# A change to a kernel

A Trainium2 kernel in raw Bass for eight cores. Each change is traced through the code before it is run; then its result is given, and at the end why.

## The inputs

From the reference program:

~~~python
kernel_name = 'mk_macaron_d1_jaxref_1024_81f2fd'
~~~

The reference program's inputs, by name, type and shape, before any split over the cores:

~~~text
L0_attn_hidden_states: float32 [8, 2048, 1024]
L0_attn_Wq: float32 [1024, 1024]
L0_attn_Wk: float32 [1024, 1024]
L0_attn_Wv: float32 [1024, 1024]
L0_attn_Wg1: float32 [128, 1024]
L0_attn_Wg2: float32 [1024, 128]
L0_attn_g_norm_weight: float32 [1024]
L0_attn_Wo: float32 [1024, 1024]
L0_ffn_q_w: float32 [1024, 1024]
L0_ffn_k_w: float32 [1024, 1024]
L0_ffn_v_w: float32 [64, 1024, 128]
L0_ffn_o_w: float32 [64, 128, 1024]
L0_ffn_sel_v_w: float32 [64, 1024]
L0_ffn_sel_o_w: float32 [64, 1024]
L0_ffn_route_scale: float32 [1]
~~~

## The kernel

This version passes the check below. Parts that the changes do not touch are left out, as marked.

~~~python
import contextlib
import numpy as np
import concourse.bass as bass
import concourse.mybir as mybir
from concourse.bass_utils import run_bass_kernel_spmd
F32 = mybir.dt.float32
BF16 = mybir.dt.bfloat16
AF = mybir.ActivationFunctionType
ALU = mybir.AluOpType
AX = mybir.AxisListType
T = 2048
D = 1024
H = 8
E = 8
NT = 16
ND = 8
NCH = 16
EPS_LN = 1e-5
# ... lines 19 to 27 left out
    def on(self, instruction):
        instruction.then_inc(self.handle, self.step)
        self.n += 1
        return self.n
class Engine:
# ... lines 33 to 35 left out
    def wait_ge(self, signal, count):
        if count > self.past.get(id(signal), 0):
            self.past[id(signal)] = count
            self.e.wait_ge(signal.handle, count * signal.step)
    def wait_bank(self, freed, bank):
        if bank in freed:
# ... lines 42 to 51 stand in the diff
    "sc_ps", "ptm", "kt_ps", "ktt", "oc_ps", "st_ps", "spb", "gb", "og", "gnws",
# ... lines 53 to 59 stand in the diff
        self.groups = {}
    def add(self, name, pieces):
        first = len(self.all)
        for source, dest in pieces:
            self.all.append((source, dest))
        self.groups[name] = (first, len(self.all))
    def last(self, name):
        return self.groups[name][1]
def head_slices(din_t, dst, dst0, h):
    out = []
    for g in range(2):
        v = din_t.ap().rearrange("p (c j) -> p c j", c=ND)
        out.append((v[:, g * 4:(g + 1) * 4, h * 128:(h + 1) * 128],
                    dst[:, dst0 + g * 512:dst0 + (g + 1) * 512].rearrange("p (c j) -> p c j", c=4)))
    return out
# ... lines 75 to 97 stand in the diff
            ahead = [("k", h + 1, g) for g in range(4)] + [("q", h + 1, g) for g in range(3)]
            close = [("q", h + 1, 3)]
    out = [("o", n - 1, j) for j in range(8)] if n > 0 else []
    if not ahead:
        held = [("o", n - 2, j) for j in range(5, 8)] if n > NSL - 4 else []
        placed = list(zip((0, 1, 3), held)) + list(zip((6, 8, 10, 12, 14), out))
    else:
        lead, rest = ahead[:6], ahead[6:]
        groups = list(lead)
        for j in range(max(len(out), len(rest))):
            groups += out[j:j + 1] + rest[j:j + 1]
        groups += close
        placed = [(k * 16 // len(groups), group) for k, group in enumerate(groups)]
    if n > 0:
        early = [p for p in placed if p[0] < 2]
        middle = [p for p in placed if 2 <= p[0] < 4]
        late = [p for p in placed if p[0] >= 4]
        placed = early + [(2, ("den", n - 1))] + middle + [(4, ("ctx", n - 1))] + late
    return placed
def final_groups():
    for j in range(5, 8):
        yield ("o", NSL - 2, j)
    yield ("den", NSL - 1)
    yield ("ctx", NSL - 1)
    for j in range(8):
# ... lines 123 to 131 stand in the diff
def build_program():
    nc = bass.Bass("TRN2", target_bir_lowering=False)
    din = {}
    def inp(name, shape, dtype=F32):
        din[name] = nc.dram_tensor(name, list(shape), dtype, kind="ExternalInput")
# ... lines 137 to 145 left out
    gsc = nc.dram_tensor("gsc", [2 * 64, T], BF16)
# ... lines 147 to 152 left out
    with stk:
        X = sb("X", 128, NT * D, F32)
        XN = sb("XN", 128, ND * T, BF16)
        ARN = sb("ARN", 128, 16384, BF16)
# ... lines 157 to 160 left out
        QH = sb("QH", 128, T, BF16)
        KH = sb("KH", 128, T, BF16)
        VH = sb("VH", 128, T, BF16)
        U1 = sb("U1", 128, T, F32)
        EXPT = sb("EXPT", 128, 1024, BF16)
        CTXH = sb("CTXH", 128, 1024, BF16)
        GTM = sb("GTM", 128, NT * 64, F32)
        GOTM = sb("GOTM", 128, NT * 64, BF16)
        GFMH = sb("GFMH", 128, 1024, BF16)
        SCR = sb("SCR", 128, 512, F32)
        SC2 = sb("SC2", 128, 512, F32)
        LNS = sb("LNS", 128, 64, F32)
        IDT = sb("IDT", 128, 128, BF16)
        TRIU = sb("TRIU", 128, 128, BF16)
        ONESB = sb("ONESB", 128, 128, BF16)
        ONESF = sb("ONESF", 128, 128, F32)
        VACC = sb("VACC", 128, 256, F32)
        CTXN = sb("CTXN", 128, 512, BF16)
        ROUTE = sb("ROUTE", 128, 1, F32)
        GNW = sb("GNW", 128, ND, F32)
        PSP = psr("psp", 128, 2048, F32)
        PSB = [PSP[:, i * 512:(i + 1) * 512] for i in range(4)] + [
            psr("psb4", 128, 512, F32)[:, :], psr("psb5", 128, 512, F32)[:, :]]
        PBB = [psr(f"pbb{i}", 128, 1024, BF16) for i in range(2)]
        G1 = KH
# ... lines 186 to 195 stand in the diff
         S.sc_ps, S.ptm, S.kt_ps, S.ktt, S.oc_ps, S.st_ps, S.spb, S.gb, S.og, S.gnws,
# ... lines 197 to 205 stand in the diff
            slot = (idx % 4) * 2048
            if kind < 2:
                src = din[("wk_t", "wq_t")[kind]]
                return (head_slices(src, WA, slot, 2 * hp) + head_slices(src, WA, slot + 1024, 2 * hp + 1))
            src = din["wv_t"].ap().rearrange("p (c j) -> p c j", c=ND)
# ... lines 211 to 226 left out
        def slot_loads(f, n):
            h, q4 = n // 4, n % 4
# ... lines 229 to 235 left out
            elif q4 < 3:
                if h + 2 < H:
                    out.append((("fv0", "fv1")[q4 - 1], f, h + 2))
                elif f == 0 and h + 1 == H:
                    out += [("gw", 2 * q4 - 2), ("gw", 2 * q4 - 1)]
            elif h + 1 < H:
                out.append(("fo0", f, h + 1))
# ... lines 243 to 254 stand in the diff
                contents["fv1", f, h] = value_pieces(f, h)[8:]
                contents["fo0", f, h] = output_pieces(f, h)[:8]
                contents["fo1", f, h] = output_pieces(f, h)[8:]
        for idx in range(12):
            contents["gw", idx] = gla_weights(idx)
# ... lines 260 to 263 left out
        P = Pieces()
# ... lines 265 to 274 left out
        BANK = bank_numbers()
        def FH(f, h):
            return f * H + h
        def FHQ(f, h, q4):
            return (f * H + h) * 4 + q4
# ... lines 280 to 305 left out
        BA = PSB[0:2]
        BSC = PSB[2:4]
        BO = PSB[4:6]
        BKT = PBB[0]
        BST = PBB[1][:, :].bitcast(F32)
# ... lines 311 to 317 stand in the diff
        DEN = (SCR, SC2)
        BS = PSB[4:6]
        BCTX = (PBB[0][:, :].bitcast(F32), PBB[1][:, :].bitcast(F32))
        def KHB(h):
# ... lines 322 to 338 stand in the diff
            gp = Engine(e)
            def cast_piece(p):
                gp.wait_ge(S.stg[p % 2], p // 2 + 1)
                S.cast.on(gp.e.tensor_copy(P.all[p][1], STG[:, (p % 2) * 512:(p % 2 + 1) * 512]))
            def cast(name):
                for p in range(*P.groups[name]):
                    cast_piece(p)
            def wait_free(name):
                kind = name[0] if isinstance(name, tuple) else name
                if kind == "fv0":
                    h = name[2] - 2
                    if h == 0:
                        gp.wait_ge(S.v_ps, (FH(name[1], 0) * NT + NT) * 2)
                    else:
                        gp.wait_ge(S.o_ps, FHQ(name[1], h - 1, 3) * 8 + 8)
                elif kind == "fo0":
                    gp.wait_ge(S.v_ps, (FH(name[1], name[2]) * NT + NT) * 2)
                elif kind == "qk":
                    gp.wait_ge(S.qk_ps, FH(name[1], name[2]) * 8)
                elif kind == "wg1":
                    gp.wait_ge(S.qk_ps, H * 8)
                elif kind == "gw":
                    gp.wait_ge(S.v_ps, H * 32)
                elif kind == "wo0":
                    gp.wait_ge(S.o_ps, FHQ(0, 6, 3) * 8 + 8)
            def add_exponentials(f, n, t2):
                r = SL(f, n) * NT + t2
                acc = DEN[n % 2][:, 0:512]
# ... lines 367 to 372 stand in the diff
                    S.den.on(gp.e.tensor_tensor(acc, acc, ES(r), ALU.add))
            for f in range(2):
                if f == 1:
                    gp.wait_ge(S.vp_ps, NU * 2)
                    cast(("fv0", 1, 0))
# ... lines 378 to 385 stand in the diff
                else:
                    for name in early[0]:
                        cast(name)
                for n in range(NSL):
# ... lines 390 to 400 left out
                if f == 0:
                    cast("wo1")
                    for idx in range(4, 12):
                        hp, kind = (idx - 4) // 3, (idx - 4) % 3
                        gp.wait_ge((S.kp_ps, S.qp_ps, S.vp_ps)[kind], (hp * 4 + 4) * 2)
                        cast(("gw", idx))
        def pe_program(e):
            pe = Engine(e)
# ... lines 409 to 449 stand in the diff
                pe.wait_ge(S.cast, P.last(("fv1", f, h)))
                pe.wait_bank(freed, b)
                for dc in range(ND):
                    last = mm(PSB[b], XN[:, dc * T + i * 128:dc * T + (i + 1) * 128],
                              w[:, dc * 1024 + eg * 512:dc * 1024 + (eg + 1) * 512], dc == 0, dc == ND - 1)
                S.v_ps.on(last)
# ... lines 456 to 462 stand in the diff
                    last = pe.e.transpose(PSB[b].bitcast(BF16)[0:64, tl * 128:(tl + 1) * 128],
                                          GOTM[:, i * 64:(i + 1) * 64], IDT[:, :])
                S.gt_ps.on(last)
# ... lines 466 to 471 stand in the diff
                freed[b] = (S.lden, SL(f, n) + 1)
            def output_group(f, n, j):
                b = BANK["o", n, j]
# ... lines 475 to 477 left out
                pe.wait_ge(S.cast, P.last(("fo1", f, n // 4)))
# ... lines 479 to 484 left out
            def group(f, g):
                if g[0] == "sel":
                    select_gates(f, g[1])
                elif g[0] in ("q", "k"):
                    head_group(f, "qk".index(g[0]), g[1], g[2])
                elif g[0] == "v":
                    expert_group(f, g[1], g[2], g[3])
                elif g[0] == "gt":
                    gate_transposes(f, g[1])
                elif g[0] == "den":
                    denominators(f, g[1])
                elif g[0] == "o":
                    output_group(f, g[1], g[2])
# ... lines 498 to 505 stand in the diff
                freed[4 + r % 2] = (S.es, f * NSL * NT + r + 1)
            def context(f, r):
                n, t2 = r // NT, r % NT
                h = n // 4
                pe.wait_ge(S.es, f * NSL * NT + r + 1)
                pe.wait_ge(S.vh, FH(f, h) * NT + t2 + 1)
                if t2 == 0:
                    pe.wait_bank(freed, ("t", n % 2))
                last = mm(BCTX[n % 2], VHB(h)[:, t2 * 128:(t2 + 1) * 128], ES(r), t2 == 0, t2 == NT - 1)
                if t2 == NT - 1:
# ... lines 516 to 523 stand in the diff
                    placed = slot_groups(n)
                    for t2 in range(NT):
                        r = n * NT + t2
                        if r + 2 < NSL * NT:
# ... lines 528 to 534 left out
            def key_group(u, z):
                hp, q4 = u // 4, u % 4
                pe.wait_ge(S.cast, P.last(("gw", hp * 3)))
# ... lines 538 to 544 left out
            def query_group(u, z):
                hp, q4 = u // 4, u % 4
                pe.wait_ge(S.cast, P.last(("gw", hp * 3 + 1)))
# ... lines 548 to 554 left out
            def value_group(u, g):
                hp, q4 = u // 4, u % 4
                pe.wait_ge(S.cast, P.last(("gw", hp * 3 + 2)))
# ... lines 558 to 566 left out
            def gate_group(u, z):
                hp, q4 = u // 4, u % 4
                h = 2 * hp + z
                pe.wait_ge(S.cast, P.last("wg2"))
                pe.wait_ge(S.g1_ev, q4 + 1)
# ... lines 572 to 592 left out
            def chunk(u, j):
                first = u % 4 == 0 and j == 0
                c = slice(j * 128, (j + 1) * 128)
                for z in range(2):
# ... lines 597 to 602 left out
                    if not first:
                        pe.wait_ge(S.spb, u * 4 + j)
# ... lines 605 to 626 left out
            def output_job(i, dh):
                n = i * 2 + dh
                pe.wait_ge(S.og, UZ(12 + i // 4, 1) + 1)
                pe.wait_ge(S.cast, P.last("wo1"))
                pe.wait_bank(freed, n % 4)
                for hh in range(H):
                    last = mm(PSB[n % 4], ARN[:, hh * T + i * 128:hh * T + (i + 1) * 128],
                              WB[:, hh * 1024 + dh * 512:hh * 1024 + (dh + 1) * 512], hh == 0, hh == H - 1)
                S.wo_ps.on(last)
# ... lines 636 to 643 stand in the diff
                                  XN[:, dc * T + g * 512:dc * T + (g + 1) * 512], dc == 0, dc == ND - 1)
                    S.g1_ps.on(last)
                    freed[g % 2] = (S.g1_ev, g + 1)
# ... lines 647 to 674 left out
                for i in range(NT):
                    if i == 4:
# ... lines 677 to 731 stand in the diff
                        act.wait_ge(S.s_ps, r + 1)
                        if t2 >= 4:
                            act.wait_ge(S.den, SL(f, n) * 15 + max(1, t2 - 4))
                        else:
                            act.wait_ge(S.den, SL(f, n - 1) * 15 + t2 + 12)
# ... lines 737 to 743 stand in the diff
                for z in range(2):
                    act.wait_ge(S.kp_ps, UZ(u, z) + 1)
                    act.wait_ge(S.kcp, UZ(u - 1, z) + 1)
                    act.wait_ge(S.ksc, UZ(u - 1, z) + 1)
                    S.ke.on(act.e.activation(KF(z), BA[z], AF.Exp))
# ... lines 749 to 754 left out
            def inverse(q4):
                act.wait_ge(S.iv, q4 + 1)
                S.ivl.on(act.e.activation(INV[:, q4 * 4:(q4 + 1) * 4], INV[:, q4 * 4:(q4 + 1) * 4], AF.Ln))
                act.wait_ge(S.ivl, q4 + 1)
                S.inv.on(act.e.activation(INV[:, q4 * 4:(q4 + 1) * 4], INV[:, q4 * 4:(q4 + 1) * 4],
                                          AF.Exp, scale=-0.5))
            def queries(u):
                for z in range(2):
# ... lines 763 to 768 stand in the diff
                    if u + 1 < NU:
                        front(u + 1)
                    if u >= 13:
                        inverse(u - 13)
                    if u + 1 < NU:
                        queries(u + 1)
                    for z in range(2):
                        act.wait_ge(S.gp_ps, UZ(u, z) + 1)
                        act.wait_ge(S.og, UZ(u - 1, z) + 1)
                        S.gb.on(act.e.activation(GB[z][:, 0:512], BA[z], AF.Silu))
                    for z in range(2):
                        act.wait_ge(S.oc_ps, UZ(u, z) + 1)
                        act.wait_ge(S.og, UZ(u, z) + 1)
# ... lines 782 to 797 stand in the diff
                act.wait_ge(S.o_ev, FHQ(1, H - 1, q4) * 8 + tl * 2 + 2)
                S.y_out.on(act.e.dma_start(y.ap()[:, i * D:(i + 1) * D], X[:, i * D:(i + 1) * D]))
            act.wait_ge(S.y_out, NT)
# ... lines 801 to 853 stand in the diff
                dve.wait_ge(S.g_f, S.g_f.on(v.tensor_tensor(w, m1, m2, ALU.add)))
# ... lines 855 to 877 stand in the diff
                S.gt_ev.on(v.tensor_copy(GFMH[0:64, (g % 2) * 512:(g % 2 + 1) * 512],
                                         PSB[BANK["gt", g]].bitcast(BF16)[0:64, 0:512]))
            def evict_head(f, wi, h, g):
# ... lines 881 to 894 stand in the diff
                        dve.wait_ge(S.v_ps, (FH(f, h) * NT + i) * 2 + eg + 1)
                        part = PSB[BANK["v", h, i, eg]][:, step * 128:(step + 1) * 128]
                        gcol = GTM[:, i * 64 + h * 8 + x:i * 64 + h * 8 + x + 1]
                        if step == 0:
                            S.vacc.on(v.tensor_scalar(vacc[eg], part, gcol, None, ALU.mult))
                        else:
                            dve.wait_ge(S.vacc, n + 2 * step + eg - 1)
                            S.vacc.on(v.scalar_tensor_tensor(vacc[eg], part, gcol, vacc[eg], ALU.mult, ALU.add))
                dve.wait_ge(S.vacc, n + 8)
                S.vh.on(v.tensor_tensor(VHB(h)[:, i * 128:(i + 1) * 128], vacc[0], vacc[1], ALU.add))
            def gated_context(f, n):
                m = SL(f, n)
                dve.wait_ge(S.rden, m + 1)
                dve.wait_ge(S.ctx_ps, m + 1)
# ... lines 909 to 911 left out
                dve.wait_ge(S.gbc, m + 1)
                dve.wait_ge(S.o_ps, m * 8)
                for tl in range(4):
                    c = slice(tl * 128, (tl + 1) * 128)
                    S.gctx.on(v.tensor_tensor(
                        GCTX.rearrange("p (x t) -> p x t", x=E)[:, :, c],
                        CTXN[:, c].rearrange("p (o t) -> p o t", o=1).to_broadcast([128, E, 128]),
                        GBC.rearrange("p (x t) -> p x t", x=E)[:, :, c], ALU.mult))
            def out_add(f, n, j):
                ti, dh = (n % 4) * 4 + j // 2, j % 2
                dve.wait_ge(S.o_ps, SL(f, n) * 8 + j + 1)
# ... lines 923 to 930 stand in the diff
                    value_tile(f, g[1], g[2])
                elif g[0] == "gt":
                    evict_gates(f, g[1])
                elif g[0] == "ctx":
                    gated_context(f, g[1])
# ... lines 936 to 943 stand in the diff
                for g in final_groups():
                    group(f, g)
# ... lines 946 to 965 left out
            def sum_squares(u):
                hp, q4 = u // 4, u % 4
# ... lines 968 to 974 left out
                if hp == 3:
                    dve.wait_ge(S.ssq, u + 1)
                    S.iv.on(v.tensor_scalar(INV[:, q4 * 4:(q4 + 1) * 4], ssq, 1.0 / D, EPS_GLA,
                                            ALU.mult, ALU.add))
            def output_add(i, dh):
                n = i * 2 + dh
                dve.wait_ge(S.wo_ps, n + 1)
                dve.wait_ge(S.inv, i // 4 + 1)
# ... lines 983 to 989 stand in the diff
                    S.g1_ev.on(v.tensor_copy(G1[:, g * 512:(g + 1) * 512], BA[g % 2]))
                for z in range(2):
# ... lines 992 to 996 left out
                for u in range(NU):
# ... lines 998 to 1019 left out
                    for z in range(2):
                        h = (u // 4) * 2 + z
                        o = ARN[:, h * T + (u % 4) * 512:h * T + (u % 4 + 1) * 512]
                        dve.wait_ge(S.oc_ps, UZ(u, z) + 1)
# ... lines 1024 to 1029 left out
                            evict_values(u + 1, g)
                for i in range(NT):
                    if i == 4:
# ... lines 1033 to 1043 stand in the diff
            def _(t):
                pe_program(t)
            @blk.vector
            def _(v):
                dve_program(v)
            @blk.scalar
            def _(s):
                act_program(s)
            @blk.gpsimd
            def _(g):
                pool_program(g)
            @blk.sync
            def _(s):
                sp_program(s)
    return nc
def _prep_host(inputs):
# ... lines 1060 to 1091 left out
    sel = np.concatenate([sv, so], axis=0).T
# ... lines 1093 to 1108 left out
~~~

## The check

Each version is built for the chip and then run in the instruction-level simulator with its race detector on. The run must end, and the outputs must be finite and agree with the reference within bounds. A version can fail by a data race, a semaphore race, a deadlock, NaN or inf, wrong values, a read of memory that it has not written, or a refusal by the build. The simulator fills memory that was never written with NaN and refuses most reads of bytes that still belong to an earlier tile. The race detector takes semaphore waits and drains, with what follows from them, as order. Queue order serves between TensorE's matmuls and transposes, except in the row-tile case below; on another engine it does not order a compute instruction's write after an earlier compute instruction's read, whatever the distance. It also counts as data races, when nothing orders them, two engines on one PSUM bank and 32-partition quadrant, reads included; two matmuls from different row tiles of one tiling mode into one bank and quadrant; and two Pool instructions in which different Q7 cores both read or both write the same 16 partitions, the cores being counted from each operand's start partition. A wait on an engine's compute instruction covers its earlier compute instructions. Most reads of SBUF or PSUM bytes last written under another tensor's name are refused, padding included.

## Change 1, to the kernel above

~~~diff
--- before.py
+++ after.py
@@ -42,10 +42,10 @@
             self.wait_ge(*freed[bank])
 COMPUTE_SIGNALS = (
     "cast",
-    "ln_var", "ln_veps", "ln_rstd", "ln_half", "ln_nmr", "ln_xst", "ln_tp", "ln_xn", "ln_act",
+    "ln_var", "ln_veps", "ln_lg", "ln_rstd", "ln_half", "ln_nmr", "ln_xst", "ln_tp", "ln_xn0", "ln_xn1",
     "sel_ps", "sig", "g_m1", "g_eq1", "g_mk", "g_m2", "g_f", "g_w1", "g_w2", "g_eq2", "g_e1", "g_e2",
-    "gate",
-    "gt_ps", "gt_ev", "qk_ps", "qk_ev", "v_ps", "vacc", "vh", "s_ps", "es", "ctx_ps",
+    "vgate", "ogate",
+    "gt_ps", "gt_ev", "qk_ps", "qk_ev", "qk0_ev", "v_ps", "vacc", "vh", "s_ps", "es", "ctx_ps",
     "den", "dn_ps", "lden", "rden", "cs", "gctx", "o_ps", "o_ev",
     "g1_ps", "g1_ev", "kp_ps", "qp_ps", "vp_ps", "gp_ps", "pq_ev", "vev",
     "ke", "kcp", "ksc", "kcy", "klz", "kiz", "qm",
@@ -53,7 +53,7 @@
     "sqb", "sq_ps", "ssq", "iv", "ivl", "inv",
     "wo_ps", "wo_add",
 )
-DMA_SIGNALS = ("const_in", "stg0", "stg1", "gsc0", "gsc1", "gbc", "y_out")
+DMA_SIGNALS = ("ident_in", "const_in", "stg0", "stg1", "gsc0", "gsc1", "gbc", "y_out")
 class Pieces:
     def __init__(self):
         self.all = []
@@ -75,23 +75,25 @@
 def columns(din_t, col0, ncols, dst, dst0):
     return [(din_t.ap()[:, col0 + i * 512:col0 + (i + 1) * 512],
              dst[:, dst0 + i * 512:dst0 + (i + 1) * 512]) for i in range(ncols // 512)]
-FSEL0 = 4096
 NSL = H * 4
-def prologue_groups():
-    for g in range(4):
-        yield ("sel", g)
-        yield ("k", 0, g)
-        yield ("q", 0, g)
-    for i in range(NT):
-        yield ("v", 0, i, 0)
-        yield ("v", 0, i, 1)
-        if i in (1, 3, 5, 7):
-            yield ("gt", i // 2)
+def prologue_groups(g):
+    return [("sel", g), ("k", 0, g), ("q", 0, g)]
 def slot_groups(n):
     h, q4 = n // 4, n % 4
+    if n == 0:
+        placed = []
+        for i in range(NT):
+            placed += [(i, ("v", 0, i, 0)), (i, ("v", 0, i, 1))]
+            if i in (1, 3, 5, 7):
+                placed.append((i, ("og", i // 2)))
+            if i in (2, 4, 6, 8):
+                placed.append((i, ("gt", i // 2 - 1)))
+        return placed
     ahead, close = [], []
     if h + 1 < H:
-        if q4 < 3:
+        if n in (1, 2):
+            ahead = [("v", 1, i, eg) for i in range(8 * n - 8, 8 * n) for eg in range(2)]
+        elif q4 < 3:
             ahead = [("v", h + 1, i, eg) for i in range((0, 5, 10)[q4], (5, 10, 16)[q4])
                      for eg in range(2)]
         else:
@@ -123,9 +125,9 @@
         yield ("o", NSL - 1, j)
 def bank_numbers():
     banks = {}
-    for group in (list(prologue_groups()) + [g for n in range(NSL) for _, g in slot_groups(n)]
+    for group in ([g for k in range(4) for g in prologue_groups(k)] + [g for n in range(NSL) for _, g in slot_groups(n)]
                   + list(final_groups())):
-        if group[0] != "ctx":
+        if group[0] not in ("ctx", "og"):
             banks[group] = len(banks) % 4
     return banks
 NU = 16
@@ -186,10 +188,11 @@
         class S:
             pass
         S.x_in = [Signal(stk.enter_context(nc.semaphore(f"x_in{i}")), 16) for i in range(NT)]
-        (S.cast, S.ln_var, S.ln_veps, S.ln_rstd, S.ln_half, S.ln_nmr, S.ln_xst, S.ln_tp, S.ln_xn, S.ln_act,
+        (S.cast, S.ln_var, S.ln_veps, S.ln_lg, S.ln_rstd, S.ln_half, S.ln_nmr, S.ln_xst, S.ln_tp,
+         S.ln_xn0, S.ln_xn1,
          S.sel_ps, S.sig, S.g_m1, S.g_eq1, S.g_mk, S.g_m2, S.g_f, S.g_w1, S.g_w2, S.g_eq2, S.g_e1, S.g_e2,
-         S.gate,
-         S.gt_ps, S.gt_ev, S.qk_ps, S.qk_ev, S.v_ps, S.vacc, S.vh, S.s_ps, S.es, S.ctx_ps,
+         S.vgate, S.ogate,
+         S.gt_ps, S.gt_ev, S.qk_ps, S.qk_ev, S.qk0_ev, S.v_ps, S.vacc, S.vh, S.s_ps, S.es, S.ctx_ps,
          S.den, S.dn_ps, S.lden, S.rden, S.cs, S.gctx, S.o_ps, S.o_ev,
          S.g1_ps, S.g1_ev, S.kp_ps, S.qp_ps, S.vp_ps, S.gp_ps, S.pq_ev, S.vev,
          S.ke, S.kcp, S.ksc, S.kcy, S.klz, S.kiz, S.qm,
@@ -197,9 +200,10 @@
          S.sqb, S.sq_ps, S.ssq, S.iv, S.ivl, S.inv,
          S.wo_ps, S.wo_add) = (
             Signal(stk.enter_context(nc.semaphore(n)), 1) for n in COMPUTE_SIGNALS)
-        S.const_in, S.stg0, S.stg1, S.gsc0, S.gsc1, S.gbc, S.y_out = (
+        S.ident_in, S.const_in, S.stg0, S.stg1, S.gsc0, S.gsc1, S.gbc, S.y_out = (
             Signal(stk.enter_context(nc.semaphore(n)), 16) for n in DMA_SIGNALS)
         S.stg = (S.stg0, S.stg1)
+        S.ln_xn = (S.ln_xn0, S.ln_xn1)
         S.gsc = (S.gsc0, S.gsc1)
         def gla_weights(idx):
             hp, kind = idx // 3, idx % 3
@@ -243,12 +247,13 @@
             elif f == 0:
                 out.append("wo0")
             return out
+        FSEL = GFMH
         contents = {"wg1": columns(din["wg1_t"], 0, 1024, QKW, 0),
                     "wg2": columns(din["wg2_t"], 0, 1024, QKW, 1024),
                     "wo0": columns(din["wo_t"], 0, 8192, WB, 0)[:8],
                     "wo1": columns(din["wo_t"], 0, 8192, WB, 0)[8:]}
         for f in range(2):
-            contents["fsel", f] = columns(din["fsel_t"], 0, 1024, ARN, FSEL0)
+            contents["fsel", f] = columns(din["fsel_t"], 0, 1024, FSEL, 0)
             for h in range(H):
                 contents["qk", f, h] = head_pieces(h)
                 contents["fv0", f, h] = value_pieces(f, h)[:8]
@@ -311,7 +316,11 @@
         def ES(r):
             return (EXPT[:, 0:512], EXPT[:, 512:1024], CTXH[:, 0:512], CTXH[:, 512:1024])[r % 4]
         UB = U1[:, :].bitcast(BF16)
-        GSCR = ARN[:, 0:4096].bitcast(F32)
+        LNT = VH
+        EXPF = EXPT[:, :].bitcast(F32)
+        CTXF = CTXH[:, :].bitcast(F32)
+        VSCR = (EXPF[:, 0:256], EXPF[:, 256:512], CTXF[:, 0:256])
+        OSCR = tuple(ARN[:, k * 512:(k + 1) * 512].bitcast(F32) for k in range(3))
         GCTX = ARN[:, 0:4096]
         GBC = ARN[:, 4096:8192]
         RDEN = GOTM[:, :].bitcast(F32)
@@ -322,17 +331,24 @@
             return KH[:, :] if h % 2 == 0 else UB[:, 2048:4096]
         def VHB(h):
             return VH[:, :] if h % 2 == 0 else UB[:, 0:2048]
+        def QK0(f, wi, g):
+            return f * 8 + 2 * g + 1 - wi
         def QKN(f, h, wi, g):
-            return FH(f, h) * 8 + (2 * g + 1 - wi if h == 0 else (1 - wi) * 4 + g)
+            return (f * (H - 1) + h - 1) * 8 + (1 - wi) * 4 + g
         def SL(f, n):
             return f * NSL + n
         def UZ(u, z):
             return u * 2 + z
         def sp_program(e):
             sp = Engine(e)
-            for i in range(0, NT, 2):
+            def load_x(i):
                 S.x_in[i].on(sp.e.dma_start(X[:, i * D:(i + 1) * D], din["x"].ap()[:, i * D:(i + 1) * D]))
+            load_x(1)
+            load_x(3)
             for p in range(len(P.all)):
+                if p == P.last(("qk", 0, 0)):
+                    for i in range(8, NT):
+                        load_x(i)
                 sp.wait_ge(S.cast, p - 1)
                 S.stg[p % 2].on(sp.e.dma_start(STG[:, (p % 2) * 512:(p % 2 + 1) * 512], P.all[p][0]))
         def pool_program(e):
@@ -367,6 +383,8 @@
                 gp.wait_ge(S.es, r + 1)
                 if t2 == 1:
                     gp.wait_ge(S.dn_ps, SL(f, n) - 1)
+                    if n == 1:
+                        gp.wait_ge(S.ogate, f * 4 + 4)
                     S.den.on(gp.e.tensor_tensor(acc, ES(r - 1), ES(r), ALU.add))
                 else:
                     gp.wait_ge(S.den, SL(f, n) * 15 + t2 - 1)
@@ -378,8 +396,9 @@
                     cast(("fv1", 1, 0))
                     gp.wait_ge(S.gp_ps, NU * 2)
                     cast(("qk", 1, 0))
+                    gp.wait_ge(S.oc_ps, NU * 2)
+                    cast(("fsel", 1))
                     gp.wait_ge(S.wo_ps, 32)
-                    cast(("fsel", 1))
                     cast(("fv0", 1, 1))
                     cast(("fv1", 1, 1))
                     cast(("fo0", 1, 0))
@@ -409,41 +428,42 @@
             freed = {}
             def mm(out, lhsT, rhs, start, stop):
                 return pe.e.matmul(out, lhsT, rhs, start=start, stop=stop, skip_group_check=True)
-            def layernorm(ln):
-                if ln == 0:
-                    pe.wait_ge(S.const_in, 6)
-                for i in range(NT):
+            def layernorm(ln, g):
+                pe.wait_ge(S.ident_in, 1)
+                for i in range(4 * g, 4 * g + 4):
                     pe.wait_ge(S.ln_xst, ln * NT + i + 1)
                     pe.wait_bank(freed, ("t", i % 2))
                     for dc in range(ND):
                         last = pe.e.transpose(PBB[i % 2][:, dc * 128:(dc + 1) * 128],
-                                              ARN[:, (i % 2) * D + dc * 128:(i % 2) * D + (dc + 1) * 128],
+                                              LNT[:, (i % 2) * D + dc * 128:(i % 2) * D + (dc + 1) * 128],
                                               IDT[:, :])
                     S.ln_tp.on(last)
-                    freed[("t", i % 2)] = (S.ln_xn, ln * NT + i + 1)
+                    freed[("t", i % 2)] = (S.ln_xn[i % 2], ln * 8 + i // 2 + 1)
             def select_gates(f, g):
                 b = BANK["sel", g]
                 pe.wait_ge(S.cast, P.last(("fsel", f)))
-                pe.wait_ge(S.ln_xn, 2 * f * NT + 4 * g + 4)
+                pe.wait_ge(S.ln_xn0, 2 * f * 8 + 2 * g + 2)
+                pe.wait_ge(S.ln_xn1, 2 * f * 8 + 2 * g + 2)
                 pe.wait_bank(freed, b)
                 for tl in range(4):
                     i = 4 * g + tl
                     for dc in range(ND):
                         last = mm(PSB[b][:, tl * 128:(tl + 1) * 128],
                                   XN[:, dc * T + i * 128:dc * T + (i + 1) * 128],
-                                  ARN[:, FSEL0 + dc * 128:FSEL0 + (dc + 1) * 128], dc == 0, dc == ND - 1)
+                                  FSEL[:, dc * 128:(dc + 1) * 128], dc == 0, dc == ND - 1)
                 S.sel_ps.on(last)
                 freed[b] = (S.sig, f * 4 + g + 1)
             def head_group(f, wi, h, g):
                 b = BANK["qk"[wi], h, g]
                 pe.wait_ge(S.cast, P.last(("qk", f, h)))
-                pe.wait_ge(S.ln_xn, 2 * f * NT + 4 * g + 4)
+                pe.wait_ge(S.ln_xn0, 2 * f * 8 + 2 * g + 2)
+                pe.wait_ge(S.ln_xn1, 2 * f * 8 + 2 * g + 2)
                 pe.wait_bank(freed, b)
                 for dc in range(ND):
                     last = mm(PSB[b], QKW[:, wi * 1024 + dc * 128:wi * 1024 + (dc + 1) * 128],
                               XN[:, dc * T + g * 512:dc * T + (g + 1) * 512], dc == 0, dc == ND - 1)
                 S.qk_ps.on(last)
-                freed[b] = (S.qk_ev, QKN(f, h, wi, g) + 1)
+                freed[b] = (S.qk0_ev, QK0(f, wi, g) + 1) if h == 0 else (S.qk_ev, QKN(f, h, wi, g) + 1)
             def expert_group(f, h, i, eg):
                 b = BANK["v", h, i, eg]
                 w = value_weights(f, h)
@@ -456,7 +476,7 @@
                 freed[b] = (S.vacc, (FH(f, h) * NT + i) * 8 + 7 + eg)
             def gate_transposes(f, g):
                 b = BANK["gt", g]
-                pe.wait_ge(S.gate, (f * 4 + g) * 2 + 2)
+                pe.wait_ge(S.ogate, f * 4 + g + 1)
                 pe.wait_bank(freed, b)
                 for tl in range(4):
                     i = 4 * g + tl
@@ -466,6 +486,7 @@
                 freed[b] = (S.gt_ev, f * 4 + g + 1)
             def denominators(f, n):
                 b = BANK["den", n]
+                pe.wait_ge(S.const_in, 5)
                 pe.wait_ge(S.den, SL(f, n) * 15 + 15)
                 pe.wait_bank(freed, b)
                 S.dn_ps.on(mm(PSB[b], ONESF[:, :], DEN[n % 2][:, 0:512], True, True))
@@ -498,8 +519,12 @@
             def scores(f, r):
                 n, t2 = r // NT, r % NT
                 h, q4 = n // 4, n % 4
-                pe.wait_ge(S.qk_ev, QKN(f, h, 1, t2 // 4) + 1)
-                pe.wait_ge(S.qk_ev, QKN(f, h, 0, q4) + 1)
+                if h == 0:
+                    pe.wait_ge(S.qk0_ev, QK0(f, 1, t2 // 4) + 1)
+                    pe.wait_ge(S.qk0_ev, QK0(f, 0, q4) + 1)
+                else:
+                    pe.wait_ge(S.qk_ev, QKN(f, h, 1, t2 // 4) + 1)
+                    pe.wait_ge(S.qk_ev, QKN(f, h, 0, q4) + 1)
                 pe.wait_bank(freed, 4 + r % 2)
                 S.s_ps.on(mm(BS[r % 2], KHB(h)[:, t2 * 128:(t2 + 1) * 128],
                              QH[:, q4 * 512:(q4 + 1) * 512], True, True))
@@ -516,8 +541,10 @@
                     S.ctx_ps.on(last)
                     freed[("t", n % 2)] = (S.cs, SL(f, n) + 1)
             def ffn(f):
-                for g in prologue_groups():
-                    group(f, g)
+                for k in range(4):
+                    layernorm(2 * f, k)
+                    for g in prologue_groups(k):
+                        group(f, g)
                 scores(f, 0)
                 scores(f, 1)
                 for n in range(NSL):
@@ -636,8 +663,12 @@
                 freed[n % 4] = (S.wo_add, n + 1)
             def gla():
                 pe.wait_ge(S.cast, P.last("wg1"))
+                layernorm(1, 0)
                 for g in range(4):
-                    pe.wait_ge(S.ln_xn, NT + 4 * g + 4)
+                    if g < 3:
+                        layernorm(1, g + 1)
+                    pe.wait_ge(S.ln_xn0, 8 + 2 * g + 2)
+                    pe.wait_ge(S.ln_xn1, 8 + 2 * g + 2)
                     pe.wait_bank(freed, g % 2)
                     for dc in range(ND):
                         last = mm(BA[g % 2], QKW[:, dc * 128:(dc + 1) * 128],
@@ -677,55 +708,72 @@
                         squares(NU - 1)
                     for dh in range(2):
                         output_job(i, dh)
-            layernorm(0)
             ffn(0)
-            layernorm(1)
             gla()
-            layernorm(2)
             ffn(1)
         def act_program(e):
             act = Engine(e)
-            def layernorm(ln):
-                for G in range(2):
-                    i0 = 8 * G
-                    va = LNS[:, 32 + i0:40 + i0]
-                    act.wait_ge(S.ln_veps, ln * 2 + G + 1)
-                    n = S.ln_act.on(act.e.activation(va, va, AF.Ln))
-                    act.wait_ge(S.ln_act, n)
-                    S.ln_rstd.on(act.e.activation(LNS[:, 48 + i0:56 + i0], va, AF.Exp, scale=-0.5))
-                    act.wait_ge(S.ln_rstd, ln * 2 + G + 1)
-                    act.wait_ge(S.ln_nmr, ln * 2 + G + 1)
-                    for i in range(i0, i0 + 8):
-                        if i >= 2:
-                            act.wait_ge(S.ln_tp, ln * NT + i - 1)
-                        S.ln_xst.on(act.e.activation(ARN[:, (i % 2) * D:(i % 2 + 1) * D], X[:, i * D:(i + 1) * D],
-                                                     AF.Identity, bias=LNS[:, 32 + i:33 + i],
-                                                     scale=LNS[:, 48 + i:49 + i]))
-            def sigmoid(f, g):
+            def normalize_tile(ln, i):
+                act.wait_ge(S.ln_nmr, ln * 4 + i // 4 + 1)
+                act.wait_ge(S.ln_tp, ln * NT + i - 1)
+                S.ln_xst.on(act.e.activation(LNT[:, (i % 2) * D:(i % 2 + 1) * D], X[:, i * D:(i + 1) * D],
+                                             AF.Identity, bias=LNS[:, 32 + i:33 + i],
+                                             scale=LNS[:, 48 + i:49 + i]))
+            def place_tile(ln, i):
+                act.wait_ge(S.ln_tp, ln * NT + i + 1)
+                dst = XN.ap().rearrange("p (c t) -> p c t", c=ND)[:, :, i * 128:(i + 1) * 128]
+                S.ln_xn1.on(act.e.copy(dst, PBB[1].ap().rearrange("p (c q) -> p c q", c=ND)))
+            def layernorm(ln, g):
+                i0 = 4 * g
+                rstd = LNS[:, 48 + i0:52 + i0]
+                act.wait_ge(S.ln_veps, ln * 4 + g + 1)
+                S.ln_lg.on(act.e.activation(rstd, rstd, AF.Ln))
+                act.wait_ge(S.ln_lg, ln * 4 + g + 1)
+                S.ln_rstd.on(act.e.activation(rstd, rstd, AF.Exp, scale=-0.5))
+                act.wait_ge(S.ln_rstd, ln * 4 + g + 1)
+                normalize_tile(ln, i0)
+                normalize_tile(ln, i0 + 1)
+                place_tile(ln, i0 + 1)
+                normalize_tile(ln, i0 + 2)
+                normalize_tile(ln, i0 + 3)
+                place_tile(ln, i0 + 3)
+            def prologue(f, g):
                 act.wait_ge(S.sel_ps, f * 4 + g + 1)
-                act.wait_ge(S.gate, (f * 4 + g) * 2)
-                S.sig.on(act.e.activation(GSCR[:, 0:512], PSB[BANK["sel", g]], AF.Sigmoid))
+                S.sig.on(act.e.activation(
+                    U1[:, :].rearrange("p (s x) -> p s x", s=2)[:, :, g * 256:(g + 1) * 256].rearrange(
+                        "p s (t c) -> p t s c", t=4),
+                    PSB[BANK["sel", g]].rearrange("p (t s c) -> p t s c", t=4, s=2), AF.Sigmoid))
+                for wi in (1, 0):
+                    act.wait_ge(S.qk_ps, f * H * 8 + 2 * g + 2 - wi)
+                    S.qk0_ev.on(act.e.copy((QH, KH)[wi][:, g * 512:(g + 1) * 512],
+                                           PSB[BANK["qk"[wi], 0, g]]))
             def reciprocal_denominators(f, n):
                 act.wait_ge(S.dn_ps, SL(f, n) + 1)
                 act.wait_ge(S.cs, SL(f, n))
                 S.lden.on(act.e.activation(RDEN, PSB[BANK["den", n]], AF.Ln))
                 act.wait_ge(S.lden, SL(f, n) + 1)
                 S.rden.on(act.e.activation(RDEN, RDEN, AF.Exp, scale=-1.0))
+            def store_gates(f, g):
+                act.wait_ge(S.gt_ev, f * 4 + g + 1)
+                S.gsc[g % 2].on(act.e.dma_start(gsc.ap()[f * 64:(f + 1) * 64, g * 512:(g + 1) * 512],
+                                                GFMH[0:64, (g % 2) * 512:(g % 2 + 1) * 512]))
             def spread_gates(f, n):
                 h, q4 = n // 4, n % 4
                 act.wait_ge(S.gsc[0], f * 2 + 2)
                 act.wait_ge(S.gsc[1], f * 2 + 2)
                 act.wait_ge(S.gctx, SL(f, n) * 4)
-                act.wait_ge(S.sel_ps, f * 4 + 4)
                 rows = gsc.ap()[f * 64 + h * 8:f * 64 + (h + 1) * 8, q4 * 512:(q4 + 1) * 512]
                 S.gbc.on(act.e.dma_start(GBC.rearrange("p (x t) -> p x t", x=E), rows.partition_broadcast(128)))
             def ffn(f):
-                for g in range(4):
-                    sigmoid(f, g)
-                for g in range(4):
-                    act.wait_ge(S.gt_ev, f * 4 + g + 1)
-                    S.gsc[g % 2].on(act.e.dma_start(gsc.ap()[f * 64:(f + 1) * 64, g * 512:(g + 1) * 512],
-                                                    GFMH[0:64, (g % 2) * 512:(g % 2 + 1) * 512]))
+                layernorm(2 * f, 0)
+                layernorm(2 * f, 1)
+                prologue(f, 0)
+                layernorm(2 * f, 2)
+                prologue(f, 1)
+                layernorm(2 * f, 3)
+                prologue(f, 2)
+                prologue(f, 3)
+                act.wait_ge(S.vgate, f * 4 + 4)
                 for n in range(NSL):
                     for t2 in range(NT):
                         r = SL(f, n) * NT + t2
@@ -737,7 +785,9 @@
                         S.es.on(act.e.activation(ES(r), BS[r % 2], AF.Exp, scale=SCALE_FFN))
                         if t2 == 4 and n > 0:
                             reciprocal_denominators(f, n - 1)
-                        if t2 == 8:
+                        if n == 0 and t2 in (3, 5, 7, 9):
+                            store_gates(f, (t2 - 3) // 2)
+                        if t2 == (8 if n else 12):
                             spread_gates(f, n)
                 reciprocal_denominators(f, NSL - 1)
             def front(u):
@@ -763,6 +813,8 @@
                     act.wait_ge(S.qp_ps, UZ(u, z) + 1)
                     S.pq_ev.on(act.e.activation(QS(u, z), BA[z], AF.Silu))
             def gla():
+                for g in range(4):
+                    layernorm(1, g)
                 front(0)
                 queries(0)
                 for u in range(NU):
@@ -782,16 +834,14 @@
                         act.wait_ge(S.sq_ps, u)
                         S.sqb.on(act.e.activation(SQ(z), BO[z], AF.Square, scale=SCALE_GLA))
                 inverse(3)
-            for i in range(1, NT, 2):
+            S.ident_in.on(act.e.dma_start(IDT[:, :], din["ident"].ap()))
+            for i in (0, 2, 4, 5, 6, 7):
                 S.x_in[i].on(act.e.dma_start(X[:, i * D:(i + 1) * D], din["x"].ap()[:, i * D:(i + 1) * D]))
-            for nm, dst in (("ident", IDT), ("triu", TRIU), ("onesb", ONESB), ("onesf", ONESF),
+            for nm, dst in (("triu", TRIU), ("onesb", ONESB), ("onesf", ONESF),
                             ("route", ROUTE), ("gnw", GNW)):
                 S.const_in.on(act.e.dma_start(dst[:, :], din[nm].ap()))
-            layernorm(0)
             ffn(0)
-            layernorm(1)
             gla()
-            layernorm(2)
             ffn(1)
             for i in range(NT):
                 q4, tl = i // 4, i % 4
@@ -801,53 +851,72 @@
         def dve_program(e):
             dve = Engine(e)
             v = dve.e
+            def statistics(ln, i):
+                if ln == 0:
+                    dve.wait_ge(S.x_in[i], 1)
+                elif ln == 1:
+                    dve.wait_ge(S.o_ev, FHQ(0, H - 1, i // 4) * 8 + (i % 4) * 2 + 2)
+                else:
+                    dve.wait_ge(S.wo_add, 2 * i + 2)
+                st = SCR[:, (i % 2) * 12:(i % 2) * 12 + 12]
+                dve.wait_ge(S.ln_var, ln * NT + i - 1)
+                v.bn_stats(st[:, 0:6], X[:, i * D:i * D + 512])
+                n = S.ln_half.on(v.bn_stats(st[:, 6:12], X[:, i * D + 512:(i + 1) * D]))
+                dve.wait_ge(S.ln_half, n)
+                S.ln_var.on(v.bn_aggr(LNS[:, 2 * i:2 * i + 2], st))
+            def variance(ln, g):
+                i0 = 4 * g
+                mv = LNS[:, 2 * i0:2 * i0 + 8].rearrange("p (i k) -> p i k", k=2)
+                rstd = LNS[:, 48 + i0:52 + i0].rearrange("p (i k) -> p i k", k=1)
+                dve.wait_ge(S.ln_var, ln * NT + i0 + 4)
+                S.ln_veps.on(v.tensor_scalar(rstd, mv[:, :, 1:2], EPS_LN, None, ALU.add))
+            def shift(ln, g):
+                i0 = 4 * g
+                mv = LNS[:, 2 * i0:2 * i0 + 8].rearrange("p (i k) -> p i k", k=2)
+                nmr = LNS[:, 32 + i0:36 + i0].rearrange("p (i k) -> p i k", k=1)
+                rstd = LNS[:, 48 + i0:52 + i0].rearrange("p (i k) -> p i k", k=1)
+                dve.wait_ge(S.ln_rstd, ln * 4 + g + 1)
+                S.ln_nmr.on(v.scalar_tensor_tensor(nmr, mv[:, :, 0:1], -1.0, rstd, ALU.mult, ALU.mult))
+            def place_tile(ln, i):
+                dve.wait_ge(S.ln_tp, ln * NT + i + 1)
+                dst = XN.ap().rearrange("p (c t) -> p c t", c=ND)[:, :, i * 128:(i + 1) * 128]
+                S.ln_xn0.on(v.tensor_copy(dst, PBB[0].ap().rearrange("p (c q) -> p c q", c=ND)))
             def layernorm(ln):
-                for i in range(NT):
-                    if ln == 0:
-                        dve.wait_ge(S.x_in[i], 1)
-                    elif ln == 1:
-                        dve.wait_ge(S.o_ev, FHQ(0, H - 1, i // 4) * 8 + (i % 4) * 2 + 2)
-                    else:
-                        dve.wait_ge(S.wo_add, 2 * i + 2)
-                    st = SCR[:, 0:12]
-                    dve.wait_ge(S.ln_var, ln * NT + i)
-                    v.bn_stats(st[:, 0:6], X[:, i * D:i * D + 512])
-                    n = S.ln_half.on(v.bn_stats(st[:, 6:12], X[:, i * D + 512:(i + 1) * D]))
-                    dve.wait_ge(S.ln_half, n)
-                    S.ln_var.on(v.bn_aggr(LNS[:, 2 * i:2 * i + 2], st))
-                for G in range(2):
-                    i0 = 8 * G
-                    mv = LNS[:, 2 * i0:2 * i0 + 16].rearrange("p (i k) -> p i k", k=2)
-                    va = LNS[:, 32 + i0:40 + i0]
-                    va3 = va.rearrange("p (i k) -> p i k", k=1)
-                    dve.wait_ge(S.ln_var, ln * NT + i0 + 8)
-                    S.ln_veps.on(v.tensor_scalar(va3, mv[:, :, 1:2], EPS_LN, None, ALU.add))
-                    dve.wait_ge(S.ln_rstd, ln * 2 + G + 1)
-                    n = S.ln_half.on(v.tensor_copy(va3, mv[:, :, 0:1]))
-                    dve.wait_ge(S.ln_half, n)
-                    n = S.ln_half.on(v.tensor_tensor(va, va, LNS[:, 48 + i0:56 + i0], ALU.mult))
-                    dve.wait_ge(S.ln_half, n)
-                    S.ln_nmr.on(v.tensor_scalar(va, va, -1.0, None, ALU.mult))
-                    for i in range(i0, i0 + 8):
-                        dve.wait_ge(S.ln_tp, ln * NT + i + 1)
-                        dst = XN.ap().rearrange("p (c t) -> p c t", c=ND)[:, :, i * 128:(i + 1) * 128]
-                        S.ln_xn.on(v.tensor_copy(dst, PBB[i % 2].ap().rearrange("p (c q) -> p c q", c=ND)))
-            def gates(f, g):
+                for i in range(4):
+                    statistics(ln, i)
+                variance(ln, 0)
+                shift(ln, 0)
+                for g in range(4):
+                    for k in range(4):
+                        if g < 3:
+                            statistics(ln, 4 * g + 4 + k)
+                        if k < 2:
+                            place_tile(ln, 4 * g + 2 * k)
+                    if g < 3:
+                        variance(ln, g + 1)
+                    if g > 0 and ln != 1:
+                        gates(ln // 2, g - 1, 0)
+                    if g < 3:
+                        shift(ln, g + 1)
+                if ln != 1:
+                    gates(ln // 2, 3, 0)
+            def gates(f, g, half):
+                done, to, scratch = ((S.vgate, GTM, VSCR), (S.ogate, GOTM, OSCR))[half]
                 dve.wait_ge(S.sig, f * 4 + g + 1)
-                dve.wait_ge(S.gate, (f * 4 + g) * 2)
+                dve.wait_ge(done, f * 4 + g)
                 if f == 0 and g == 0:
-                    dve.wait_ge(S.const_in, 6)
-                p3 = GSCR[:, 0:512].rearrange("p (g e) -> p g e", e=8)
-                e1, mk, e2 = (GSCR[:, k * 512:(k + 1) * 512] for k in (1, 2, 3))
+                    dve.wait_ge(S.const_in, 5)
+                p3 = U1[:, half * 1024 + g * 256:half * 1024 + (g + 1) * 256].rearrange("p (g e) -> p g e", e=8)
+                e1, mk, e2 = scratch
                 e13 = e1.rearrange("p (g e) -> p g e", e=8)
                 mk3 = mk.rearrange("p (g e) -> p g e", e=8)
                 e23 = e2.rearrange("p (g e) -> p g e", e=8)
-                m1, m2, w = (SC2[:, k * 64:(k + 1) * 64] for k in range(3))
+                m1, m2, w = (SC2[:, k * 32:(k + 1) * 32] for k in range(3))
                 m13 = m1.rearrange("p (g o) -> p g o", o=1)
                 m23 = m2.rearrange("p (g o) -> p g o", o=1)
                 dve.wait_ge(S.g_m1, S.g_m1.on(v.reduce_max(m13, p3, AX.X)))
                 dve.wait_ge(S.g_eq1, S.g_eq1.on(
-                    v.tensor_tensor(e13, p3, m13.to_broadcast([128, 64, 8]), ALU.is_equal)))
+                    v.tensor_tensor(e13, p3, m13.to_broadcast([128, 32, 8]), ALU.is_equal)))
                 dve.wait_ge(S.g_mk, S.g_mk.on(
                     v.scalar_tensor_tensor(mk3, e13, NEG_BIG, p3, ALU.mult, ALU.add)))
                 dve.wait_ge(S.g_m2, S.g_m2.on(v.reduce_max(m23, mk3, AX.X)))
@@ -855,23 +924,18 @@
                 dve.wait_ge(S.g_f, S.g_f.on(v.tensor_scalar(w, w, 1e-9, None, ALU.max)))
                 dve.wait_ge(S.g_f, S.g_f.on(v.reciprocal(w, w)))
                 dve.wait_ge(S.g_f, S.g_f.on(
-                    v.tensor_tensor(w, w, ROUTE[:, 0:1].to_broadcast([128, 64]), ALU.mult)))
+                    v.tensor_tensor(w, w, ROUTE[:, 0:1].to_broadcast([128, 32]), ALU.mult)))
                 n1 = S.g_w1.on(v.tensor_tensor(m1, m1, w, ALU.mult))
                 dve.wait_ge(S.g_eq2, S.g_eq2.on(
-                    v.tensor_tensor(e23, mk3, m23.to_broadcast([128, 64, 8]), ALU.is_equal)))
+                    v.tensor_tensor(e23, mk3, m23.to_broadcast([128, 32, 8]), ALU.is_equal)))
                 n2 = S.g_w2.on(v.tensor_tensor(m2, m2, w, ALU.mult))
                 dve.wait_ge(S.g_w1, n1)
-                n1 = S.g_e1.on(v.tensor_tensor(e13, e13, m13.to_broadcast([128, 64, 8]), ALU.mult))
+                n1 = S.g_e1.on(v.tensor_tensor(e13, e13, m13.to_broadcast([128, 32, 8]), ALU.mult))
                 dve.wait_ge(S.g_w2, n2)
-                n2 = S.g_e2.on(v.tensor_tensor(e23, e23, m23.to_broadcast([128, 64, 8]), ALU.mult))
+                n2 = S.g_e2.on(v.tensor_tensor(e23, e23, m23.to_broadcast([128, 32, 8]), ALU.mult))
                 dve.wait_ge(S.g_e1, n1)
                 dve.wait_ge(S.g_e2, n2)
-                e1t = e1.rearrange("p (t c) -> p t c", c=128)
-                e2t = e2.rearrange("p (t c) -> p t c", c=128)
-                S.gate.on(v.tensor_tensor(GTM[:, g * 256:(g + 1) * 256].rearrange("p (t c) -> p t c", c=64),
-                                          e1t[:, :, 0:64], e2t[:, :, 0:64], ALU.add))
-                S.gate.on(v.tensor_tensor(GOTM[:, g * 256:(g + 1) * 256].rearrange("p (t c) -> p t c", c=64),
-                                          e1t[:, :, 64:128], e2t[:, :, 64:128], ALU.add))
+                done.on(v.tensor_tensor(to[:, g * 256:(g + 1) * 256], e1, e2, ALU.add))
             def evict_gates(f, g):
                 dve.wait_ge(S.gt_ps, f * 4 + g + 1)
                 dve.wait_ge(S.gsc[g % 2], f * 2 + g // 2)
@@ -881,14 +945,14 @@
                 n = QKN(f, h, wi, g)
                 dve.wait_ge(S.qk_ps, n + 1)
                 dst = QH[:, :] if wi == 0 else KHB(h)
-                if wi == 0 and h > 0:
+                if wi == 0:
                     dve.wait_ge(S.s_ps, (SL(f, (h - 1) * 4 + g) + 1) * NT)
                 S.qk_ev.on(v.tensor_copy(dst[:, g * 512:(g + 1) * 512], PSB[BANK["qk"[wi], h, g]]))
             def value_tile(f, h, i):
                 n = (FH(f, h) * NT + i) * 8
                 vacc = (VACC[:, 0:128], VACC[:, 128:256])
                 dve.wait_ge(S.vh, FH(f, h) * NT + i)
-                dve.wait_ge(S.gate, (f * 4 + i // 4) * 2 + 1)
+                dve.wait_ge(S.vgate, f * 4 + i // 4 + 1)
                 for step in range(4):
                     for eg in range(2):
                         x = eg * 4 + step
@@ -923,8 +987,8 @@
                 x = X[:, ti * D + dh * 512:ti * D + (dh + 1) * 512]
                 S.o_ev.on(v.scalar_tensor_tensor(x, PSB[BANK["o", n, j]], 0.5, x, ALU.mult, ALU.add))
             def group(f, g):
-                if g[0] == "sel":
-                    gates(f, g[1])
+                if g[0] == "og":
+                    gates(f, g[1], 1)
                 elif g[0] in ("q", "k"):
                     evict_head(f, "qk".index(g[0]), g[1], g[2])
                 elif g[0] == "v" and g[3] == 1:
@@ -936,8 +1000,7 @@
                 elif g[0] == "o":
                     out_add(f, g[1], g[2])
             def ffn(f):
-                for g in prologue_groups():
-                    group(f, g)
+                layernorm(2 * f)
                 for n in range(NSL):
                     for _, g in slot_groups(n):
                         group(f, g)
@@ -983,7 +1046,9 @@
                 x = X[:, i * D + dh * 512:i * D + (dh + 1) * 512]
                 S.wo_add.on(v.scalar_tensor_tensor(x, PSB[n % 4], INV[:, i:i + 1], x, ALU.mult, ALU.add))
             def gla():
-                dve.wait_ge(S.ln_xn, 2 * NT)
+                layernorm(1)
+                dve.wait_ge(S.ln_xn0, 16)
+                dve.wait_ge(S.ln_xn1, 16)
                 S.gnws.on(v.tensor_scalar(GNWS, GNW[:, :], SCALE_GLA, None, ALU.mult))
                 for g in range(4):
                     dve.wait_ge(S.g1_ps, g + 1)
@@ -1033,11 +1098,8 @@
                         sum_squares(NU - 1)
                     for dh in range(2):
                         output_add(i, dh)
-            layernorm(0)
             ffn(0)
-            layernorm(1)
             gla()
-            layernorm(2)
             ffn(1)
         with nc.Block() as blk:
             @blk.tensor
~~~

### Trace

1. The diff, hunk by hunk.
   - Signals: `ln_xn` splits into `ln_xn0/1`, `gate` into `vgate/ogate`; `ln_lg`, `qk0_ev`, `ident_in` are new.
   - Groups: prologue is per g; slot 0 carries head 0's values, `og`, `gt`; slots 1 and 2 carry head 1's values. Banks follow.
   - Buffers: FSEL moves to GFMH, LNT is VH, VSCR lies in EXPT/CTXH, OSCR in ARN[0:1536], sigmoids go to U1.
   - `QK0` is new; `QKN` is renumbered without head 0.
   - SP and Act share the x loads differently; Pool gains an `ogate` wait and casts `fsel` of f=1 earlier.
   - PE: layernorm by quarters, new waits for scores and `const_in` 5.
   - Act: half of the tile placement, head 0's q/k copies, `store_gates` inside slot 0.
   - DVE: new statistics pipeline, gates by halves, `evict_head` and `value_tile` edited.

2. Layernorm scratch. `st = SCR[:, (i % 2) * 12:...]` is rewritten at tile i after `dve.wait_ge(S.ln_var, ln * NT + i - 1)`. At i=2 that is 1, so tile 0's `bn_aggr` is done; at ln=1, i=0 it is 15, so tile 14's is done, which used the same half. The first `bn_stats` carries no increment, but the `ln_half` wait covers it. This closes.

3. Can the quarter pipeline deadlock? DVE performs stats 0-3, variance 0, then shift 0 waits `ln_rstd` 1, which Act gives after `ln_veps` 1. Act's normalize of tile 2 waits `ln_tp` 1; PE's transpose of tile 2 waits `ln_xn0` 1, given by DVE's place of tile 0. In a middle trip, DVE's `gates(0, 0, 0)` waits `sig` 1, from Act's `prologue(0, 0)`, which precedes Act's layernorm quarter 2 and needs PE's sel 0. The last, gates 3, needs `sig` 4 from the final prologue. PE's k1 takes bank 0, freed by `sig` 1, also before quarter 2. No cycle appears.

4. Constants. Five DMAs now increment `const_in`, and DVE and PE wait 5; `ident_in` gets one and PE waits 1 before transposing. IDT's later use in `gate_transposes` follows on PE. Closed for the printed lines.

5. FSEL in GFMH. Could `evict_gates` overwrite it while the select matmuls read it? DVE waits `gt_ps`, whose PE transposes come after all four select groups, and a wait on an engine's compute instruction covers its earlier compute instructions. For f=1, the cast waits `oc_ps` 32. GFMH's GLA aliases are left out, so nothing further is claimed.

6. VSCR and OSCR. Act's first exponential comes after `act.wait_ge(S.vgate, f * 4 + 4)`, so EXPT and CTXH are no longer gate scratch by then. SCR as DEN[0] is protected by the same chain through `es`; SC2 as DEN[1] by Pool's `gp.wait_ge(S.ogate, f * 4 + 4)` at n=1. GCTX over OSCR: `gated_context` waits `gbc`, which follows `gsc`, `gt_ev`, `gt_ps` and finally `ogate` 4. Good.

7. Slot 0 stalls. Act at t2=3 waits `gt_ev` 1. PE issues gt 0 at place 2, after `ogate` 1 from DVE's og 0 at place 1; DVE evicts it after value tile 2. `es` 3 only needs the score issued at t2=1. The store at t2=9 needs gt 3, placed at 8. It proceeds.

8. U1 aliases. `VHB(1)` is U1[0:1024], the value gates' sigmoids, consumed before `vgate` 4; `KHB(1)` is U1[1024:2048], consumed by og in slot 0, before slot 3 writes keys. No trouble in placement.

9. The renumbered index. `QKN` returns `(f * (H - 1) + h - 1) * 8 + (1 - wi) * 4 + g`, an index for `qk_ev`, which no longer counts head 0. Its waits in `scores` and in `freed[b]` for h>0 match: head 1's first key evict is count 1. But `evict_head` keeps
   `n = QKN(f, h, wi, g)`
   `dve.wait_ge(S.qk_ps, n + 1)`.
   Does `qk_ps` also skip head 0? No: `head_group` runs `S.qk_ps.on(last)` for every head, head 0 included, and Act's prologue waits `f * H * 8 + 2 * g + 2 - wi`, with H * 8 = 64 per half.

10. Numbers. f=0, head 1, key g=0: n = 0, so DVE waits `qk_ps` ≥ 1. The matmul is PE's ninth such group, so 9 is the count that proves it done. Head 0's eight groups made `qk_ps` 8 in the prologue, so the waits of 1 to 8 for head 1 all pass at once. At h=7, q, g=3, the wait is 6*8+4+3+1 = 56 where 64 is due. For f=1, h=1 it is 57 where 64+8+1 = 73 is due.

11. Does another wait cover it? In slot 3, `ahead` begins with k(1,0), placed at 0, before `den` at 2 and `ctx` at 4. On DVE the preceding work is slot 2's groups, whose `v_ps` and `o_ps` increments PE issues before the k(1,0) matmul. `evict_head` for a key has no other wait: the `s_ps` wait is only for `wi == 0`. So `S.qk_ev.on(v.tensor_copy(dst[...], PSB[BANK["qk"[wi], h, g]]))` reads that bank with nothing ordering it after PE's eight matmuls into it.

12. For q, `s_ps` ≥ `(SL(f, (h - 1) * 4 + g) + 1) * NT` is 16 for h=1, g=0: the scores of slot 0, far earlier than slot 3's q matmul. It closes nothing.

13. Consequence. PE writes a bank × quadrant while VectorE may read it; the Trainium skill's PSUM page makes such an overlap a collision and asks for a semaphore guard by bank. The copy may also take the bank's old contents as keys, and those values would be finite. The detector needs no overlap, only the missing order, so the race stands on every schedule and comes before any comparison of values.

14. Weighing. Scratch, constants and prologue ordering close; the `qk_ps` wait is low by one head for f=0 and two for f=1, for every head after 0. The forecast is a data race on a PSUM bank between the PE's head-1 key projection and the Vector engine's copy of it; wrong values would be the later symptom.

Verdict before the run: it fails with a data race (chance of passing: 4 in 100).

### Result

The version failed with a data race.

~~~text
PsumBankConflict: PSUM bank conflict (core 0): DVE READ(psp) and the earlier PE WRITE(psp) both use PSUM bank 2, partitions 0-31, and nothing orders them: the earlier instruction is PE instruction #1085 and engine DVE is only synchronized with PE instructions through #1075.
Prior Instruction I-1345 :  PE Matmult out=[dt.float32@psp_set+1024:[[2048, 128], [1, 512]]] in=[dt.bfloat16@XN_set+14336:[[16384, 128], [1, 512]], dt.bfloat16@QKW_set+1920:[[2048, 128], [1, 128]]] start_tensor_calc=False stop_tensor_calc=True tile_size=(128, 128) tile_position=(0, 0)  update:S[qk_ps]++1
Current Instruction I-18616 : DVE TensorCopy out=[dt.bfloat16@U1_set+2048:[[4096, 128], [1, 512]]] in=[dt.float32@psp_set+1024:[[2048, 128], [1, 512]]]  update:S[qk_ev]++1
~~~

## Trying a fix

Steps 9 to 11 found this fault. PE #1085 ends k(1, 0) with QKW+1920 in bank 2; the DVE copy to U1+2048 is `KHB(1)`, g=0. Its `qk_ps` wait is 1 where 9 is due, so DVE knows PE only through #1075.

~~~diff
--- before.py
+++ after.py
@@ -943,5 +943,5 @@
                                          PSB[BANK["gt", g]].bitcast(BF16)[0:64, 0:512]))
             def evict_head(f, wi, h, g):
-                n = QKN(f, h, wi, g)
+                n = FH(f, h) * 8 + (1 - wi) * 4 + g
                 dve.wait_ge(S.qk_ps, n + 1)
                 dst = QH[:, :] if wi == 0 else KHB(h)
~~~

`qk_ps` counts all heads, so head 1's first key waits for 9 and f=1, h=1 for 73, the PE issue order in both halves. `QKN` stays right for `qk_ev`. PE issues each group before anything that needs its copy, so the higher counts should not deadlock. The risk is a second fault hidden behind this early stop, likely in aliases on left-out lines of the middle section or the second half. Chance of passing: 85 in 100.

The patched version failed with a data race.

~~~text
RaceCondition: Single-core race (core 0)
WRITE(GFMH) without proper synchronization with prior op WRITE(GFMH) which is DVE instruction #2193, but this WRITE is only synchronized with DVE instructions through #2192.
Prior Instruction I-22223 : DVE TensorCopy out=[dt.bfloat16@GFMH_set+256:[[1024, 128], [1, 256]]] in=[dt.float32@pbb1_set:[[512, 128], [1, 256]]]  update:S[spb]++1
Current Instruction I-32539 :  PL TensorCopy out=[dt.bfloat16@GFMH_set:[[1024, 128], [1, 512]]] in=[dt.float32@STG_set:[[1024, 128], [1, 512]]]  update:S[cast]++1
~~~

### A second try, on top of the first

The first fault is gone; the run now reaches one that it hid, which step 5 left open. GFMH holds scratch in the middle section. DVE #2193 copies `pbb1` to GFMH+256 and increments `spb`; Pool's `fsel` cast for f=1 then writes GFMH+0, 512 wide, knowing DVE only through #2192. `chunk` waits `u * 4 + j`, at most 63, so the copy after the last chunk likely has no PE reader, and `oc_ps` 32 cannot cover it. The change sent `fsel` to GFMH and moved its cast ahead of `wo_ps` 32. Pool needs a wait on DVE past that copy. `wo_add` 1 serves: `output_add(0, 0)` follows the whole `u` loop, and a wait covers DVE's earlier instructions. It needs no guess at the `spb` total and keeps the cast early; `oc_ps` 32 stays for the PE.

~~~diff
--- before.py
+++ after.py
@@ -398,4 +398,5 @@
                     cast(("qk", 1, 0))
                     gp.wait_ge(S.oc_ps, NU * 2)
+                    gp.wait_ge(S.wo_add, 1)
                     cast(("fsel", 1))
                     gp.wait_ge(S.wo_ps, 32)
~~~

`wo_add` 1 comes after every middle-section DVE write to GFMH, so the cast is ordered after #2193. No cycle shows: the first output add needs `wo_ps` 1 and `inv` 1, and Pool's casts for the output weights precede this wait, which itself precedes `wo_ps` 32. The remaining risk is another alias in the second half, such as VH, U1 or EXPT, though DVE starts its last layernorm only after all output adds. Chance of passing: 84 in 100.

The patched version passed the check.

The pass confirms both waits together; the `wo_add` wait was not run alone, and the patched version was not run on a chip. Both faults are cured. The `wo_add` wait brings more order than the copy itself needs: the `fsel` cast now also waits for the first output job, `inv` 1 and the first output add. That the last copy has no PE reader, and that it stands in the `u` loop, rest on left-out lines.

## Why change 1 failed

An index may serve two signals only while each group has the same count on both. In the starting kernel `QKN` counted head 0 for `qk_ps` and `qk_ev` alike, so the first key copy of head 1 waited for 9. The change took head 0 out of `qk_ev` alone, while `head_group` still increments `qk_ps` for every head.

The second rule: a buffer moved onto another phase's scratch needs order after that phase's last writer as well as its last reader. The starting kernel cast `fsel` of f=1 into ARN after `wo_ps` 32, so GFMH was not touched there. The change moved both the place and the time, and `oc_ps` 32 gave no order after the Vector engine's last copy.

A chip is exposed to the first fault too (not run): the PSUM page of the Trainium skill makes overlapping TensorE and VectorE access to one bank and quadrant a collision, and the copy can read old bytes.

The trace in hindsight. The forecast was right by the true cause, and steps 9 to 12 decided it. Their recounts hold: 1 against 9 for head 1's first key copy, 56 against 64 for the last f=0 query, 57 against 73 for f=1, head 1.

Step 7 leans on left-out lines: "`es` 3 only needs the score issued at t2=1". Read as the index r=3, it agrees with the printed `r + 2` guard, but the call itself is not printed. The stall argument does not turn on it.

Step 5 left GFMH's aliases open, so step 14's "Scratch, constants and prologue ordering close" claims more than was shown. The second run found a race exactly there: the Pool cast of `fsel` for f=1 was not ordered after a Vector engine write of GFMH. The first run had stopped before it.

To carry over. When some producers' evictions move to a new semaphore and an index function is renumbered for the old one, recount every other wait that uses that index: here `qk_ps` still counted head 0 while `qk_ev` no longer did. When a buffer moves onto scratch of another phase, order its first write after that scratch's last writer too, since a wait on the readers may not cover a last write that nobody reads.
